# A change to a kernel

A Trainium2 kernel in raw Bass. Each change is traced through the code before it is run; then its result is given, and at the end why.

## The kernel

This version passes the check below.

~~~python
from contextlib import ExitStack
import concourse.bass as bass
from concourse import mybir
from concourse.alu_op_type import AluOpType as ALU
F32 = mybir.dt.float32
F32R = mybir.dt.float32r
I32 = mybir.dt.int32
ACT = mybir.ActivationFunctionType
P = 128
TILES = 4
HALVES = 2
ROWS = 8
RING = 8
COVER = {"cols": 1.0, "zt": 1.0, "h1": 0.25, "h2": 0.25, "y": 0.25}
COVER_STAGE = 2.5
LEAD = 7
SLOTS = 32
QUAD = 4
BANK = 512
HOT = 5
def build(nc, dense_t, ids, hot_ids, tables, hot_tables, w1, b1, w2, b2, w3, out):
    nf = len(tables)
    nh = len(hot_tables)
    feats = nf + nh + 1
    batch = dense_t.shape[1]
    n_super = TILES * P
    n_half = n_super // HALVES
    tiles_half = TILES // HALVES
    supers = batch // n_super
    groups = P // QUAD
    assert n_super // QUAD == P and batch % n_super == 0 and 2 * n_half == BANK
    pairs = feats * (feats - 1) // 2
    kz = 117
    n_kz = pairs // kz
    assert kz * n_kz == pairs
    d1, d2 = w1.shape[1], w2.shape[1]
    m1, m2 = d1 // P, d2 // P
    hot_rows = hot_tables[0].shape[0]
    kh = hot_rows // ROWS
    assert kh <= P and all(t.shape[0] == hot_rows for t in hot_tables)
    turn_groups = [list(range(f, min(f + 4, nf))) for f in range(0, nf, 4)]
    n_turn = len(turn_groups)
    fills_half = nh + tiles_half * n_turn
    per_fill = BANK // (QUAD * feats)
    n_gram = groups // per_fill
    assert n_gram * per_fill == groups
    gram_half = tiles_half * n_gram
    groups_half = tiles_half * groups
    pair_start = [q * feats - q * (q + 1) // 2 for q in range(feats)]
    col_groups = [list(range(q, min(q + 4, feats - 1))) for q in range(0, feats - 1, 4)]
    n_cols = len(col_groups)
    tail = ([("cols", g) for g in range(n_cols)] + [("zt", k) for k in range(n_kz)]
            + [("h1", m) for m in range(m1)] + [("h2", m) for m in range(m2)] + [("y", 0)])
    tail_count = {kind: len([1 for key in tail if key[0] == kind]) for kind in ("cols", "zt", "h1", "h2", "y")}
    tail_bank = {key: j % 2 for j, key in enumerate(tail)}
    tail_nth = {key: j // 2 for j, key in enumerate(tail)}
    tail_per = [len([j for j in range(len(tail)) if j % 2 == b]) for b in range(2)]
    parts = {"cols": 1, "zt": 1, "h1": n_kz + 1, "h2": m1, "y": 1}
    tail_steps = [("tail", key, part) for key in tail for part in range(parts[key[0]])]
    items = HALVES * nh
    chunks = items * ROWS
    assert items % 2 == 0 and nh >= 5
    def chunk_steps(at):
        step = [("chunk", at)]
        if (at + LEAD - 1) % (2 * ROWS) == 0:
            step.append(("ids", (at + LEAD) // (2 * ROWS)))
        return step
    early = 2 * ROWS
    first_steps = [("ids", 0)] + [step for at in range(early) for step in chunk_steps(at)]
    def plan(first, last):
        steps = []
        for half in range(HALVES):
            tail_half = [] if first and half == 0 else [(*step, half) for step in tail_steps]
            turns = [[("turn", half * tiles_half + k, g) for g in range(n_turn)] for k in range(tiles_half)]
            n = nh * ROWS - early
            tail_at = [0.0]
            for _, key, part, *_ in tail_half:
                ends = part == parts[key[0]] - 1 and key[1] == tail_count[key[0]] - 1
                tail_at.append(tail_at[-1] + (COVER_STAGE if ends else COVER[key[0]]))
            scale = 1.1 * n / tail_at[-1] if tail_half else 0
            turn_at = [(i * (n // ROWS) // n_turn + 1) * ROWS - 1 for i in range(n_turn)]
            for i in range(n):
                steps += [step for step, at in zip(tail_half, tail_at) if i - 1 < at * scale <= i]
                steps += chunk_steps(half * nh * ROWS + early + i)
                steps += [turn for turn, at in zip(turns[0], turn_at) if at == i]
            steps += [step for step, at in zip(tail_half, tail_at) if at * scale > n - 1]
            assert len([s for s in steps if s[0] == "tail" and s[3] == half]) == len(tail_half)
            m = half * gram_half
            for i in range(n_gram):
                steps += turns[1][i * n_turn // n_gram:(i + 1) * n_turn // n_gram]
                steps.append(("gram", m + i))
            m += n_gram
            at = (half + 1) * nh * ROWS
            for i in range(n_gram):
                steps.append(("gram", m + i))
                if half == 0 or not last:
                    for c in range(i * early // n_gram, (i + 1) * early // n_gram):
                        steps += chunk_steps(at + c)
            steps.append(("xt free",))
        return [step for step in steps if not last or step != ("ids", items // 2)]
    fill_steps = [("hot", s[1] // ROWS) if s[0] == "chunk" else s for s in first_steps + plan(True, True)
                  if s[0] == "turn" or (s[0] == "chunk" and s[1] % ROWS == 0)]
    fill_no = {step: n for n, step in enumerate(fill_steps)}
    fills = len(fill_steps)
    assert fills == HALVES * fills_half
    with ExitStack() as ctx:
        def sb(name, shape, dt=F32):
            return ctx.enter_context(nc.sbuf_tensor(name, shape, dt))
        def psum(name, shape):
            return ctx.enter_context(nc.psum_tensor(name, shape, F32))
        def sem(name):
            return ctx.enter_context(nc.semaphore(name))
        ident = sb("ident", [P, P])
        ids_sb = [sb(f"ids_sb{k}", [P, nf], I32) for k in range(TILES)]
        raw = [sb(f"raw{k}", [P, nf, P]) for k in range(TILES)]
        xt = sb("xt", [P, n_half, SLOTS])
        dense_sb = sb("dense_sb", [P, batch])
        hot_hi = sb("hot_hi", [P, nh, ROWS, P], F32R)
        hot_lo = sb("hot_lo", [P, nh, ROWS, P], F32R)
        ids_row = sb("ids_row", [nh, batch], F32R)
        pick = sb("pick", [nh, nh, P], F32R)
        row_no = sb("row_no", [P, ROWS])
        onehot = sb("onehot", [P, RING, n_half], F32R)
        gram = sb("gram", [P, groups_half, feats])
        z = sb("z", [P, QUAD, pairs])
        zt_hi = sb("zt_hi", [P, n_kz, n_half], F32R)
        zt_lo = sb("zt_lo", [P, n_kz, n_half], F32R)
        h1 = sb("h1", [P, m1, n_half])
        h1_hi = sb("h1_hi", [P, m1, n_half], F32R)
        h1_lo = sb("h1_lo", [P, m1, n_half], F32R)
        h2 = sb("h2", [P, m2, n_half])
        w1z_hi = sb("w1z_hi", [P, n_kz, d1], F32R)
        w1z_lo = sb("w1z_lo", [P, n_kz, d1], F32R)
        w1d_sb = sb("w1d_sb", [P, d1])
        w2_hi = sb("w2_hi", [P, m1, d2], F32R)
        w2_lo = sb("w2_lo", [P, m1, d2], F32R)
        w3_sb = sb("w3_sb", [P, m2])
        b1_sb = sb("b1_sb", [P, m1])
        b2_sb = sb("b2_sb", [P, m2])
        hot_in = [buf[0:kh, n * ROWS:(n + 1) * ROWS, :].rearrange("p a b -> p (a b)")
                  for buf, count in ((raw[3], 2), (raw[2], 2), (raw[1], 2)) for n in range(count)]
        assert len(hot_in) >= nh
        ids_row_in = xt[0:nh, :, :].rearrange("j b f -> j (b f)")[:, 0:batch].bitcast(I32)
        w1z_in = gram[:, :, :].rearrange("p g q -> p (g q)")[0:kz, 0:n_kz * d1]
        w2_in = z[:, :, :].rearrange("p s c -> p (s c)")[:, 0:m1 * d2]
        pick_in = z[0:nh, :, :].rearrange("j s c -> j (s c)")[:, 0:nh * P]
        x_ps = [psum(f"x_ps{b}", [P, BANK]) for b in range(3)]
        ids_ps = psum("ids_ps", [P, 2, n_half])
        gram_ps = [psum(f"gram_ps{b}", [P, BANK]) for b in range(2)]
        tail_ps = [psum(f"tail_ps{b}", [P, BANK]) for b in range(2)]
        slots_opened = sem("slots_opened")
        slot_ids_opened = sem("slot_ids_opened")
        ids_opened = sem("ids_opened")
        stages_opened = sem("stages_opened")
        ids_in = [sem(f"ids_in{k}") for k in range(TILES)]
        rows_in = [[sem(f"rows_in{k}_{g}") for g in range(n_turn)] for k in range(TILES)]
        hot_landed = [sem(f"hot_landed{j}") for j in range(nh)]
        ids_row_landed = sem("ids_row_landed")
        dense_in = sem("dense_in")
        weights_in = sem("weights_in")
        weights_rounded = sem("weights_rounded")
        weights_split = sem("weights_split")
        zt_rounded = sem("zt_rounded")
        h1_rounded = sem("h1_rounded")
        h1_split = sem("h1_split")
        ident_ready = sem("ident_ready")
        consts_ready = sem("consts_ready")
        hot_rounded = sem("hot_rounded")
        hot_split = sem("hot_split")
        ids_row_ready = sem("ids_row_ready")
        xt_cleared = sem("xt_cleared")
        ids_full = sem("ids_full")
        chunk_ready = sem("chunk_ready")
        chunk_used = sem("chunk_used")
        turn_full = [sem(f"turn_full{k}") for k in range(TILES)]
        x_copied = sem("x_copied")
        dense_copied = sem("dense_copied")
        gram_full = sem("gram_full")
        gram_act = sem("gram_act")
        gram_dve = sem("gram_dve")
        tail_full = {kind: sem(f"{kind}_full") for kind in tail_count}
        tail_copied = [sem(f"tail_copied{b}") for b in range(2)]
        y_stored = sem("y_stored")
        block = ctx.enter_context(nc.Block())
        def reach(eng, which, value):
            if not isinstance(value, int) or value > 0:
                eng.wait_ge(which, value)
        def gram_copy(eng, copy, done, quads, T, m):
            eng.wait_ge(gram_full, T * (HALVES * gram_half) + (m + 1))
            if m % gram_half == 0:
                reach(eng, tail_full["cols"], T * (HALVES * n_cols) + m // gram_half * n_cols)
            for s in quads:
                rows = slice(32 * s, 32 * s + 32)
                src = gram_ps[m % 2][rows, 0:per_fill * QUAD * feats].rearrange(
                    "p (g c) -> p g c", g=per_fill)[:, :, s * feats:(s + 1) * feats]
                last = copy(gram[rows, per_fill * (m % gram_half):per_fill * (m % gram_half + 1), :], src)
            last.then_inc(done, 1)
        def counted(T, half, per_half, more):
            return T * (HALVES * per_half) + ((half - 1) * per_half + more)
        def tail_copy(eng, copy, T, half, key):
            kind, j = key
            bank = tail_bank[key]
            ps = tail_ps[bank]
            eng.wait_ge(tail_full[kind], counted(T, half, tail_count[kind], j + 1))
            if kind == "cols":
                for c, q in enumerate(col_groups[j]):
                    src = ps[0:groups_half, c * P:(c + 1) * P].rearrange("g (s p) -> g s p", s=QUAD)[:, :, q + 1:feats]
                    last = copy(z[0:groups_half, :, pair_start[q]:pair_start[q] + feats - 1 - q], src)
            elif kind == "zt":
                src = ps[0:kz, 0:n_half].rearrange("p (s g) -> p g s", s=QUAD)
                nc.scalar.copy(zt_hi[0:kz, j, :].rearrange("p (g s) -> p g s", s=QUAD), src).then_inc(zt_rounded, 1)
                return
            elif kind == "h1":
                first = nc.scalar.activation(h1[:, j, :], ps[:, 0:n_half], ACT.Relu, bias=b1_sb[:, j:j + 1])
                first.then_inc(tail_copied[bank], 1)
                eng.wait_ge(tail_copied[bank], counted(T, half, tail_per[bank], tail_nth[key] + 1))
                nc.scalar.copy(h1_hi[:, j, :], h1[:, j, :]).then_inc(h1_rounded, 1)
                return
            elif kind == "h2":
                last = nc.scalar.activation(h2[:, j, :], ps[:, 0:n_half], ACT.Relu, bias=b2_sb[:, j:j + 1])
            else:
                last = nc.scalar.copy(dense_sb[0:1, bass.ds(counted(T, half, n_half, 0), n_half)], ps[0:1, 0:n_half])
            last.then_inc(tail_copied[bank], 1)
        def last_by_vector(key):
            return key[0] == "cols" and tail_bank[key] == 1
        def tail_split(dve, T, half, key):
            kind, j = key
            bank = tail_bank[key]
            if kind == "zt":
                dve.wait_ge(zt_rounded, counted(T, half, n_kz, j + 1))
                src = tail_ps[bank][0:kz, 0:n_half].rearrange("p (s g) -> p g s", s=QUAD)
                hi, lo = (part[0:kz, j, :].rearrange("p (g s) -> p g s", s=QUAD) for part in (zt_hi, zt_lo))
                nc.vector.tensor_tensor(lo, src, hi.bitcast(F32), ALU.subtract).then_inc(tail_copied[bank], 1)
            elif kind == "h1":
                dve.wait_ge(h1_rounded, counted(T, half, m1, j + 1))
                nc.vector.tensor_tensor(h1_lo[:, j, :], h1[:, j, :], h1_hi[:, j, :].bitcast(F32),
                                        ALU.subtract).then_inc(h1_split, 1)
        @block.sync
        def _(sp):
            for k in range(TILES):
                sp.dma_start(ids_sb[k][:, :], ids[:, k, :]).then_inc(ids_in[k], 16)
            sp.dma_start(ids_row_in, hot_ids).then_inc(ids_row_landed, 16)
            for j in range(nh):
                sp.dma_start(hot_in[j], hot_tables[j].rearrange("(p c) d -> p (c d)", c=ROWS)).then_inc(
                    hot_landed[j], 16)
            sp.dma_start(dense_sb[:, :], dense_t).then_inc(dense_in, 16)
            sp.dma_start(w1z_in.rearrange("p (k n) -> p k n", k=n_kz),
                         w1[0:pairs, :].rearrange("(k p) n -> p k n", p=kz)).then_inc(weights_in, 16)
            sp.dma_start(w1d_sb[:, :], w1[pairs:pairs + P, :]).then_inc(weights_in, 16)
            sp.dma_start(w3_sb[:, :], w3).then_inc(weights_in, 16)
            sp.dma_start(b1_sb[:, :], b1).then_inc(weights_in, 16)
            sp.dma_start(b2_sb[:, :], b2).then_inc(weights_in, 16)
            sp.wait_ge(ids_row_ready, 2)
            sp.dma_start(w2_in.rearrange("p (k n) -> p k n", k=m1),
                         w2.rearrange("(k p) n -> p k n", p=P)).then_inc(weights_in, 16)
            with sp.Fori(1, supers) as T:
                for k in range(TILES):
                    sp.wait_ge(turn_full[k], T * n_turn)
                    sp.sem_inc(slot_ids_opened, 1)
                    sp.dma_start(ids_sb[k][:, :], ids[:, bass.ds(T * TILES + k, 1), :].rearrange(
                        "p o f -> p (o f)")).then_inc(ids_in[k], 16)
        @block.gpsimd
        def _(pool):
            nc.gpsimd.memset(ident[:, :], 0.0).then_inc(consts_ready, 1)
            nc.gpsimd.memset(pick_in, 0.0).then_inc(consts_ready, 1)
            pool.wait_ge(consts_ready, 2)
            nc.gpsimd.affine_select(out=ident[:, :], in_=ident[:, :], compare_op=ALU.not_equal, fill=1.0, base=0,
                                    pattern=[[-1, P]], channel_multiplier=1).then_inc(ident_ready, 1)
            pick3 = pick_in.rearrange("j (k p) -> j k p", k=nh)
            nc.gpsimd.affine_select(out=pick3, in_=pick3, compare_op=ALU.not_equal, fill=1.0, base=0,
                                    pattern=[[-1, nh], [0, P]], channel_multiplier=1).then_inc(consts_ready, 1)
            nc.gpsimd.iota(row_no[:, :], pattern=[[1, ROWS]], base=0, channel_multiplier=ROWS,
                           allow_small_or_imprecise_dtypes=True).then_inc(consts_ready, 1)
            def gathers(T):
                for k in range(TILES):
                    pool.wait_ge(ids_in[k], (T + 1) * 16)
                    reach(pool, turn_full[k], T * n_turn)
                    if isinstance(T, int) and k > 0:
                        pool.wait_ge(hot_split, nh)
                    pool.sem_inc(slots_opened, 1)
                    for g, fs in enumerate(turn_groups):
                        for f in fs:
                            nc.gpsimd.indirect_dma_start(
                                out=raw[k][:, f, :], out_offset=None, in_=tables[f],
                                in_offset=bass.IndirectOffsetOnAxis(ap=ids_sb[k][:, f:f + 1], axis=0),
                            ).then_inc(rows_in[k][g], 16)
            gathers(0)
            with pool.Fori(1, supers) as T:
                gathers(T)
        @block.tensor
        def _(pe):
            def x_free(T, n):
                reach(pe, x_copied, T * fills + (n - (len(x_ps) - 1) if n > 0 else 0))
                return x_ps[n % len(x_ps)]
            def turn_rows(T, k, g):
                pe.wait_ge(rows_in[k][g], (T + 1) * (16 * len(turn_groups[g])))
                ps = x_free(T, fill_no["turn", k, g])
                for c, f in enumerate(turn_groups[g]):
                    last = nc.tensor.transpose(ps[:, c * P:(c + 1) * P], raw[k][:, f, :], ident[:, :])
                last.then_inc(turn_full[k], 1)
            def hot_ids_spread(T, pair):
                reach(pe, chunk_ready, T * chunks + pair * 2 * ROWS)
                pe.sem_inc(ids_opened, 1)
                for i in range(2):
                    half, j = divmod(2 * pair + i, nh)
                    last = nc.tensor.matmul(ids_ps[:, i, :], pick[:, j, :],
                                            ids_row[:, bass.ds(T * n_super + half * n_half, n_half)],
                                            start=True, stop=True)
                last.then_inc(ids_full, 1)
            def hot_chunk(T, at):
                item, c = divmod(at, ROWS)
                half, j = divmod(item, nh)
                n = fill_no["hot", item]
                ps = (x_free(T, n) if c == 0 else x_ps[n % len(x_ps)])[:, 0:n_half]
                if isinstance(T, int) and T == 0 and half == 0 and c == 0:
                    pe.wait_ge(hot_split, j + 1)
                pe.wait_ge(chunk_ready, T * chunks + (at + 1))
                for table in (hot_hi, hot_lo):
                    last = nc.tensor.matmul(ps, table[0:kh, j, c, :], onehot[0:kh, at % RING, :],
                                            start=(c == 0 and table is hot_hi), stop=(c == ROWS - 1 and table is hot_lo))
                last.then_inc(chunk_used, 1)
            def products(T, m):
                for done in (gram_act, gram_dve):
                    reach(pe, done, T * (HALVES * gram_half) + (m - 1))
                for g in range(per_fill):
                    b = ((m % gram_half) * per_fill + g) * QUAD
                    col = g * QUAD * feats
                    last = nc.tensor.matmul(gram_ps[m % 2][:, col:col + QUAD * feats],
                                            xt[:, b:b + QUAD, :].rearrange("p b f -> p (b f)"),
                                            xt[:, b:b + QUAD, 0:feats], start=True, stop=True)
                last.then_inc(gram_full, 1)
            def tail_has(kind, T, half):
                for b in range(2):
                    nth = [tail_nth[key] for key in tail if key[0] == kind and tail_bank[key] == b]
                    if nth:
                        pe.wait_ge(tail_copied[b], counted(T, half, tail_per[b], max(nth) + 1))
            def tail_step(T, key, part, half):
                kind, j = key
                bank = tail_bank[key]
                ps = tail_ps[bank]
                if part == 0:
                    if j == 0:
                        if kind == "cols":
                            for done in (gram_act, gram_dve):
                                pe.wait_ge(done, counted(T, half, gram_half, gram_half))
                        elif kind == "h2":
                            pe.wait_ge(h1_split, counted(T, half, m1, m1))
                        else:
                            tail_has({"zt": "cols", "h1": "zt", "y": "h2"}[kind], T, half)
                    reach(pe, tail_copied[bank], counted(T, half, tail_per[bank], tail_nth[key]))
                    if kind in ("cols", "zt"):
                        pe.sem_inc(stages_opened, 1)
                if kind == "cols":
                    for c, q in enumerate(col_groups[j]):
                        last = nc.tensor.transpose(ps[0:groups_half, c * P:(c + 1) * P], gram[:, :, q], ident[:, :])
                elif kind == "zt":
                    for s in range(QUAD):
                        last = nc.tensor.transpose(ps[0:kz, s * groups_half:(s + 1) * groups_half],
                                                   z[0:groups_half, s, j * kz:(j + 1) * kz],
                                                   ident[0:groups_half, 0:groups_half])
                elif kind == "h1":
                    w = slice(j * P, (j + 1) * P)
                    if part == 0:
                        last = nc.tensor.matmul(ps[:, 0:n_half], w1d_sb[:, w],
                                                dense_sb[:, bass.ds(counted(T, half, n_half, 0), n_half)],
                                                start=True, stop=False)
                    else:
                        k = part - 1
                        for n, (a, b) in enumerate(((w1z_hi, zt_hi), (w1z_hi, zt_lo), (w1z_lo, zt_hi))):
                            last = nc.tensor.matmul(ps[:, 0:n_half], a[0:kz, k, w], b[0:kz, k, :],
                                                    start=False, stop=(part == n_kz and n == 2))
                elif kind == "h2":
                    for n, (a, b) in enumerate(((w2_hi, h1_hi), (w2_hi, h1_lo), (w2_lo, h1_hi))):
                        last = nc.tensor.matmul(ps[:, 0:n_half], a[:, part, j * P:(j + 1) * P], b[:, part, :],
                                                start=(part == 0 and n == 0), stop=(part == m1 - 1 and n == 2))
                else:
                    for c in range(m2):
                        last = nc.tensor.matmul(ps[0:1, 0:n_half], w3_sb[:, c:c + 1], h2[:, c, :],
                                                start=(c == 0), stop=(c == m2 - 1))
                if part == parts[kind] - 1:
                    last.then_inc(tail_full[kind], 1)
            def walk(T, steps):
                for kind, *what in steps:
                    if kind == "ids":
                        hot_ids_spread(T + what[0] // (items // 2), what[0] % (items // 2))
                    elif kind == "chunk":
                        hot_chunk(T + what[0] // chunks, what[0] % chunks)
                    elif kind == "turn":
                        turn_rows(T, *what)
                    elif kind == "tail":
                        tail_step(T, *what)
                    elif kind == "gram":
                        half, first = divmod(what[0], gram_half)
                        if first % n_gram == 0:
                            k = half * tiles_half + first // n_gram
                            pe.wait_ge(x_copied, T * fills + (fill_no["turn", k, n_turn - 1] + 1))
                            pe.wait_ge(dense_copied, T * HALVES + (half + 1))
                        products(T, *what)
            pe.wait_ge(ident_ready, 1)
            pe.wait_ge(ids_row_ready, 2)
            walk(0, first_steps)
            pe.wait_ge(weights_in, 6 * 16)
            pe.wait_ge(weights_split, 2)
            pe.wait_ge(dense_in, 16)
            walk(0, plan(True, False))
            with pe.Fori(1, supers - 1) as T:
                walk(T, plan(False, False))
            walk(supers - 1, plan(False, True))
            for _, key, part in tail_steps:
                tail_step(supers, key, part, 0)
        @block.scalar
        def _(act):
            copy = nc.scalar.copy
            def hot_copy(T, at):
                T, at = T + at // chunks, at % chunks
                half, j = divmod(at // ROWS, nh)
                act.wait_ge(chunk_used, T * chunks + (at + 1))
                copy(xt[:, :, nf + j], x_ps[fill_no["hot", at // ROWS] % len(x_ps)][:, 0:n_half]).then_inc(x_copied, 1)
                if j == 0:
                    copy(xt[:, :, nf + nh], dense_sb[:, bass.ds(T * n_super + half * n_half, n_half)]
                         ).then_inc(dense_copied, 1)
            def walk(T, steps):
                waiting, grams = [], 0
                for kind, *what in steps:
                    if kind == "chunk":
                        at = what[0]
                        if at % ROWS == ROWS - 1:
                            if at // ROWS % nh < early // ROWS and at >= early:
                                waiting.append(at)
                            else:
                                hot_copy(T, at)
                    elif kind == "xt free":
                        for m, at in enumerate(waiting):
                            if m == 0:
                                act.wait_ge(gram_full, T * (HALVES * gram_half) + grams)
                            hot_copy(T, at)
                        waiting = []
                    elif kind == "turn":
                        k, g = what
                        fs = turn_groups[g]
                        act.wait_ge(turn_full[k], T * n_turn + (g + 1))
                        n = fill_no["turn", k, g]
                        b = (k % tiles_half) * P
                        src = x_ps[n % len(x_ps)][:, 0:len(fs) * P].rearrange("p (f b) -> p b f", b=P)
                        copy(xt[:, b:b + P, fs[0]:fs[-1] + 1], src).then_inc(x_copied, 1)
                    elif kind == "tail":
                        key, part, half = what
                        if part == parts[key[0]] - 1:
                            tail_copy(act, copy, T, half, key)
                    elif kind == "gram":
                        gram_copy(act, copy, gram_act, (0, 1), T, *what)
                        grams = what[0] + 1
            for j in range(nh):
                act.wait_ge(hot_landed[j], 16)
                copy(hot_hi[0:kh, j, :, :].rearrange("p c d -> p (c d)"), hot_in[j]).then_inc(hot_rounded, 1)
            act.wait_ge(xt_cleared, 1)
            act.wait_ge(dense_in, 16)
            walk(0, first_steps)
            act.wait_ge(weights_in, 6 * 16)
            for hi, rows, src in ((w1z_hi, kz, w1z_in), (w2_hi, P, w2_in)):
                copy(hi[0:rows, :, :].rearrange("p k n -> p (k n)"), src).then_inc(weights_rounded, 1)
            act.wait_ge(weights_split, 2)
            walk(0, plan(True, False))
            with act.Fori(1, supers - 1) as T:
                walk(T, plan(False, False))
            walk(supers - 1, plan(False, True))
            for key in tail:
                if not last_by_vector(key):
                    tail_copy(act, copy, supers, 0, key)
            act.wait_ge(tail_copied[0], supers * HALVES * tail_per[0])
            act.dma_start(out, dense_sb[0:1, :]).then_inc(y_stored, 16)
            act.wait_ge(y_stored, 16)
        @block.vector
        def _(dve):
            copy = nc.vector.tensor_copy
            def make_chunk(T, at):
                item, c = divmod(at, ROWS)
                if at % (2 * ROWS) == 0:
                    dve.wait_ge(ids_full, T * (items // 2) + (item // 2 + 1))
                reach(dve, chunk_used, T * chunks + (at + 1 - RING))
                nc.vector.tensor_scalar(onehot[0:kh, at % RING, :], ids_ps[0:kh, item % 2, :],
                                        row_no[0:kh, c:c + 1], None, ALU.is_equal).then_inc(chunk_ready, 1)
            def walk(T, steps):
                for kind, *what in steps:
                    if kind == "chunk":
                        at = what[0] + LEAD
                        if at < chunks or not (isinstance(T, int) and T == supers - 1):
                            make_chunk(T + at // chunks, at % chunks)
                    elif kind == "tail":
                        key, part, half = what
                        if part == parts[key[0]] - 1:
                            tail_split(dve, T, half, key)
                    elif kind == "gram":
                        gram_copy(dve, copy, gram_dve, (2, 3), T, *what)
            dve.wait_ge(ids_row_landed, 16)
            copy(ids_row[:, :], ids_row_in).then_inc(ids_row_ready, 1)
            dve.wait_ge(ids_row_ready, 1)
            nc.vector.memset(xt[:, :, feats:], 0.0).then_inc(xt_cleared, 1)
            dve.wait_ge(consts_ready, 4)
            copy(pick[:, :, :].rearrange("j k p -> j (k p)"), pick_in).then_inc(ids_row_ready, 1)
            for j in range(nh):
                dve.wait_ge(hot_rounded, j + 1)
                nc.vector.tensor_tensor(hot_lo[0:kh, j, :, :].rearrange("p c d -> p (c d)"), hot_in[j],
                                        hot_hi[0:kh, j, :, :].rearrange("p c d -> p (c d)").bitcast(F32),
                                        ALU.subtract).then_inc(hot_split, 1)
            for at in range(LEAD):
                make_chunk(0, at)
            walk(0, first_steps)
            for n, (hi, lo, rows, src) in enumerate(((w1z_hi, w1z_lo, kz, w1z_in), (w2_hi, w2_lo, P, w2_in))):
                dve.wait_ge(weights_rounded, n + 1)
                hi, lo = (part[0:rows, :, :].rearrange("p k n -> p (k n)") for part in (hi, lo))
                nc.vector.tensor_tensor(lo, src, hi.bitcast(F32), ALU.subtract).then_inc(weights_split, 1)
            walk(0, plan(True, False))
            with dve.Fori(1, supers - 1) as T:
                walk(T, plan(False, False))
            walk(supers - 1, plan(False, True))
            for key in tail:
                if last_by_vector(key):
                    tail_copy(dve, copy, supers, 0, key)
                else:
                    tail_split(dve, supers, 0, key)
def kernel(**inputs):
    import numpy as np
    import concourse.bacc as bacc
    from concourse.bass_utils import run_bass_kernel_spmd
    batch, n_tables = inputs["ids"].shape
    rows = [inputs[f"tbl_{f}"].shape[0] for f in range(n_tables)]
    hot = sorted(range(n_tables), key=lambda f: rows[f])[:HOT]
    cold = [f for f in range(n_tables) if f not in hot]
    order = cold + hot + [n_tables]
    start = [i * (n_tables + 1) - i * (i + 1) // 2 for i in range(n_tables + 1)]
    pair_rows = [start[min(a, b)] + abs(a - b) - 1 for n, a in enumerate(order) for b in order[n + 1:]]
    w1 = np.asarray(inputs["W_top1"])
    ids = np.asarray(inputs["ids"])
    arrays = {
        "dense_t": inputs["r_dense_x"].T,
        "ids": ids[:, cold].reshape(batch // P, P, len(cold)).transpose(1, 0, 2),
        "hot_ids": ids[:, hot].T,
        "w1": np.concatenate([w1[pair_rows], w1[len(pair_rows):]]),
        "b1": np.asarray(inputs["b_top1"]).reshape(-1, P).T,
        "w2": inputs["W_top2"],
        "b2": np.asarray(inputs["b_top2"]).reshape(-1, P).T,
        "w3": np.asarray(inputs["W_top3"]).reshape(-1, P).T,
    }
    for f in range(n_tables):
        arrays[f"tbl_{f}"] = inputs[f"tbl_{f}"]
    arrays = {n: np.ascontiguousarray(a) for n, a in arrays.items()}
    nc = bacc.Bacc("TRN2", target_bir_lowering=False, num_devices=1)
    ap = {n: nc.dram_tensor(f"in_{n}", a.shape, mybir.dt.from_np(a.dtype), kind="ExternalInput").ap()
          for n, a in arrays.items()}
    y = nc.dram_tensor("y_out", (1, batch), F32, kind="ExternalOutput").ap()
    build(nc, ap["dense_t"], ap["ids"], ap["hot_ids"], [ap[f"tbl_{f}"] for f in cold], [ap[f"tbl_{f}"] for f in hot],
          ap["w1"], ap["b1"], ap["w2"], ap["b2"], ap["w3"], y)
    r = run_bass_kernel_spmd(nc, [{f"in_{n}": a for n, a in arrays.items()}], core_ids=[0])
    return r.results[0]["y_out"].reshape(batch, 1)
~~~

## The check

Each version is built for the chip and then run in the instruction-level simulator with its race detector on. The run must end, and the outputs must be finite and agree with the reference within bounds. A version can fail by a data race, a semaphore race, a deadlock, NaN or inf, wrong values, a read of memory that it has not written, or a refusal by the build. The simulator fills memory that was never written with NaN and refuses most reads of bytes that still belong to an earlier tile. The race detector takes semaphore waits and drains, with what follows from them, as order. Queue order serves between TensorE's matmuls and transposes, except in the row-tile case below; on another engine it does not order a compute instruction's write after an earlier compute instruction's read, whatever the distance. It also counts as data races, when nothing orders them, two engines on one PSUM bank and 32-partition quadrant, reads included; two matmuls from different row tiles of one tiling mode into one bank and quadrant; and two Pool instructions in which different Q7 cores both read or both write the same 16 partitions, the cores being counted from each operand's start partition. A wait on an engine's compute instruction covers its earlier compute instructions. Most reads of SBUF or PSUM bytes last written under another tensor's name are refused, padding included.

## Change 1, to the kernel above

~~~diff
--- before.py
+++ after.py
@@ -11,9 +11,10 @@
 HALVES = 2
 ROWS = 8
 RING = 8
-COVER = {"cols": 1.0, "zt": 1.0, "h1": 0.25, "h2": 0.25, "y": 0.25}
+COVER = {"cols": 1.0, "zt": 1.0, "h1": 0.2, "h2": 0.15, "y": 0.25}
 COVER_STAGE = 2.5
 LEAD = 7
+SLACK = 1
 SLOTS = 32
 QUAD = 4
 BANK = 512
@@ -55,16 +56,21 @@
     tail_bank = {key: j % 2 for j, key in enumerate(tail)}
     tail_nth = {key: j // 2 for j, key in enumerate(tail)}
     tail_per = [len([j for j in range(len(tail)) if j % 2 == b]) for b in range(2)]
-    parts = {"cols": 1, "zt": 1, "h1": n_kz + 1, "h2": m1, "y": 1}
+    layer = {kind: [("hi", "hi", k) for k in range(n)] + [("lo", "hi", k) for k in range(n)]
+             + [("hi", "lo", k) for k in range(n)] for kind, n in (("h1", n_kz), ("h2", m1))}
+    layer["h1"].insert(0, ("w", "x", 0))
+    parts = {"cols": 1, "zt": 1, "h1": -(-len(layer["h1"]) // 2), "h2": -(-len(layer["h2"]) // 2), "y": 1}
     tail_steps = [("tail", key, part) for key in tail for part in range(parts[key[0]])]
     items = HALVES * nh
     chunks = items * ROWS
     assert items % 2 == 0 and nh >= 5
     def chunk_steps(at):
         step = [("chunk", at)]
-        if (at + LEAD - 1) % (2 * ROWS) == 0:
-            step.append(("ids", (at + LEAD) // (2 * ROWS)))
+        if (at + LEAD - SLACK) % (2 * ROWS) == 0:
+            step.append(("ids", (at + LEAD - SLACK) // (2 * ROWS)))
         return step
+    def made_at(at):
+        return [c for c in range(at, at + LEAD + 1) if at == max(c, c // (2 * ROWS) * (2 * ROWS) + SLACK) - LEAD]
     early = 2 * ROWS
     first_steps = [("ids", 0)] + [step for at in range(early) for step in chunk_steps(at)]
     def plan(first, last):
@@ -123,6 +129,7 @@
         onehot = sb("onehot", [P, RING, n_half], F32R)
         gram = sb("gram", [P, groups_half, feats])
         z = sb("z", [P, QUAD, pairs])
+        zt = sb("zt", [P, n_kz, n_half])
         zt_hi = sb("zt_hi", [P, n_kz, n_half], F32R)
         zt_lo = sb("zt_lo", [P, n_kz, n_half], F32R)
         h1 = sb("h1", [P, m1, n_half])
@@ -138,7 +145,7 @@
         b1_sb = sb("b1_sb", [P, m1])
         b2_sb = sb("b2_sb", [P, m2])
         hot_in = [buf[0:kh, n * ROWS:(n + 1) * ROWS, :].rearrange("p a b -> p (a b)")
-                  for buf, count in ((raw[3], 2), (raw[2], 2), (raw[1], 2)) for n in range(count)]
+                  for buf, count in ((raw[1], 2), (raw[2], 2), (raw[3], 2)) for n in range(count)]
         assert len(hot_in) >= nh
         ids_row_in = xt[0:nh, :, :].rearrange("j b f -> j (b f)")[:, 0:batch].bitcast(I32)
         w1z_in = gram[:, :, :].rearrange("p g q -> p (g q)")[0:kz, 0:n_kz * d1]
@@ -161,6 +168,7 @@
         weights_rounded = sem("weights_rounded")
         weights_split = sem("weights_split")
         zt_rounded = sem("zt_rounded")
+        zt_split = sem("zt_split")
         h1_rounded = sem("h1_rounded")
         h1_split = sem("h1_split")
         ident_ready = sem("ident_ready")
@@ -208,39 +216,39 @@
                     last = copy(z[0:groups_half, :, pair_start[q]:pair_start[q] + feats - 1 - q], src)
             elif kind == "zt":
                 src = ps[0:kz, 0:n_half].rearrange("p (s g) -> p g s", s=QUAD)
-                nc.scalar.copy(zt_hi[0:kz, j, :].rearrange("p (g s) -> p g s", s=QUAD), src).then_inc(zt_rounded, 1)
-                return
+                first = nc.scalar.copy(zt[0:kz, j, :].rearrange("p (g s) -> p g s", s=QUAD), src)
             elif kind == "h1":
                 first = nc.scalar.activation(h1[:, j, :], ps[:, 0:n_half], ACT.Relu, bias=b1_sb[:, j:j + 1])
-                first.then_inc(tail_copied[bank], 1)
-                eng.wait_ge(tail_copied[bank], counted(T, half, tail_per[bank], tail_nth[key] + 1))
-                nc.scalar.copy(h1_hi[:, j, :], h1[:, j, :]).then_inc(h1_rounded, 1)
-                return
             elif kind == "h2":
                 last = nc.scalar.activation(h2[:, j, :], ps[:, 0:n_half], ACT.Relu, bias=b2_sb[:, j:j + 1])
             else:
                 last = nc.scalar.copy(dense_sb[0:1, bass.ds(counted(T, half, n_half, 0), n_half)], ps[0:1, 0:n_half])
-            last.then_inc(tail_copied[bank], 1)
+            if kind in ("zt", "h1"):
+                rows, whole, hi, rounded = (kz, zt, zt_hi, zt_rounded) if kind == "zt" else (P, h1, h1_hi, h1_rounded)
+                first.then_inc(tail_copied[bank], 1)
+                eng.wait_ge(tail_copied[bank], counted(T, half, tail_per[bank], tail_nth[key] + 1))
+                nc.scalar.copy(hi[0:rows, j, :], whole[0:rows, j, :]).then_inc(rounded, 1)
+            else:
+                last.then_inc(tail_copied[bank], 1)
         def last_by_vector(key):
             return key[0] == "cols" and tail_bank[key] == 1
         def tail_split(dve, T, half, key):
             kind, j = key
-            bank = tail_bank[key]
             if kind == "zt":
                 dve.wait_ge(zt_rounded, counted(T, half, n_kz, j + 1))
-                src = tail_ps[bank][0:kz, 0:n_half].rearrange("p (s g) -> p g s", s=QUAD)
-                hi, lo = (part[0:kz, j, :].rearrange("p (g s) -> p g s", s=QUAD) for part in (zt_hi, zt_lo))
-                nc.vector.tensor_tensor(lo, src, hi.bitcast(F32), ALU.subtract).then_inc(tail_copied[bank], 1)
+                nc.vector.tensor_tensor(zt_lo[0:kz, j, :], zt[0:kz, j, :], zt_hi[0:kz, j, :].bitcast(F32),
+                                        ALU.subtract).then_inc(zt_split, 1)
             elif kind == "h1":
                 dve.wait_ge(h1_rounded, counted(T, half, m1, j + 1))
                 nc.vector.tensor_tensor(h1_lo[:, j, :], h1[:, j, :], h1_hi[:, j, :].bitcast(F32),
                                         ALU.subtract).then_inc(h1_split, 1)
         @block.sync
         def _(sp):
-            for k in range(TILES):
-                sp.dma_start(ids_sb[k][:, :], ids[:, k, :]).then_inc(ids_in[k], 16)
+            sp.dma_start(ids_sb[0][:, :], ids[:, 0, :]).then_inc(ids_in[0], 16)
             sp.dma_start(ids_row_in, hot_ids).then_inc(ids_row_landed, 16)
             for j in range(nh):
+                if 0 < j < TILES:
+                    sp.dma_start(ids_sb[j][:, :], ids[:, j, :]).then_inc(ids_in[j], 16)
                 sp.dma_start(hot_in[j], hot_tables[j].rearrange("(p c) d -> p (c d)", c=ROWS)).then_inc(
                     hot_landed[j], 16)
             sp.dma_start(dense_sb[:, :], dense_t).then_inc(dense_in, 16)
@@ -276,7 +284,7 @@
                     pool.wait_ge(ids_in[k], (T + 1) * 16)
                     reach(pool, turn_full[k], T * n_turn)
                     if isinstance(T, int) and k > 0:
-                        pool.wait_ge(hot_split, nh)
+                        pool.wait_ge(hot_split, min(2 * k, nh))
                     pool.sem_inc(slots_opened, 1)
                     for g, fs in enumerate(turn_groups):
                         for f in fs:
@@ -343,10 +351,12 @@
                         if kind == "cols":
                             for done in (gram_act, gram_dve):
                                 pe.wait_ge(done, counted(T, half, gram_half, gram_half))
+                        elif kind == "h1":
+                            pe.wait_ge(zt_rounded, counted(T, half, n_kz, n_kz))
                         elif kind == "h2":
-                            pe.wait_ge(h1_split, counted(T, half, m1, m1))
+                            pe.wait_ge(h1_rounded, counted(T, half, m1, m1))
                         else:
-                            tail_has({"zt": "cols", "h1": "zt", "y": "h2"}[kind], T, half)
+                            tail_has({"zt": "cols", "y": "h2"}[kind], T, half)
                     reach(pe, tail_copied[bank], counted(T, half, tail_per[bank], tail_nth[key]))
                     if kind in ("cols", "zt"):
                         pe.sem_inc(stages_opened, 1)
@@ -358,21 +368,26 @@
                         last = nc.tensor.transpose(ps[0:kz, s * groups_half:(s + 1) * groups_half],
                                                    z[0:groups_half, s, j * kz:(j + 1) * kz],
                                                    ident[0:groups_half, 0:groups_half])
-                elif kind == "h1":
+                elif kind in layer:
+                    products_of = layer[kind]
                     w = slice(j * P, (j + 1) * P)
-                    if part == 0:
-                        last = nc.tensor.matmul(ps[:, 0:n_half], w1d_sb[:, w],
-                                                dense_sb[:, bass.ds(counted(T, half, n_half, 0), n_half)],
-                                                start=True, stop=False)
-                    else:
-                        k = part - 1
-                        for n, (a, b) in enumerate(((w1z_hi, zt_hi), (w1z_hi, zt_lo), (w1z_lo, zt_hi))):
-                            last = nc.tensor.matmul(ps[:, 0:n_half], a[0:kz, k, w], b[0:kz, k, :],
-                                                    start=False, stop=(part == n_kz and n == 2))
-                elif kind == "h2":
-                    for n, (a, b) in enumerate(((w2_hi, h1_hi), (w2_hi, h1_lo), (w2_lo, h1_hi))):
-                        last = nc.tensor.matmul(ps[:, 0:n_half], a[:, part, j * P:(j + 1) * P], b[:, part, :],
-                                                start=(part == 0 and n == 0), stop=(part == m1 - 1 and n == 2))
+                    for n in range(2 * part, min(2 * part + 2, len(products_of))):
+                        a, b, k = products_of[n]
+                        if b == "lo" and k == 0 and j == 0:
+                            if kind == "h1":
+                                pe.wait_ge(zt_split, counted(T, half, n_kz, n_kz))
+                            else:
+                                pe.wait_ge(h1_split, counted(T, half, m1, m1))
+                        if b == "x":
+                            weights, moving = w1d_sb[:, w], dense_sb[:, bass.ds(counted(T, half, n_half, 0), n_half)]
+                        elif kind == "h1":
+                            weights = {"hi": w1z_hi, "lo": w1z_lo}[a][0:kz, k, w]
+                            moving = {"hi": zt_hi, "lo": zt_lo}[b][0:kz, k, :]
+                        else:
+                            weights = {"hi": w2_hi, "lo": w2_lo}[a][:, k, w]
+                            moving = {"hi": h1_hi, "lo": h1_lo}[b][:, k, :]
+                        last = nc.tensor.matmul(ps[:, 0:n_half], weights, moving,
+                                                start=(n == 0), stop=(n == len(products_of) - 1))
                 else:
                     for c in range(m2):
                         last = nc.tensor.matmul(ps[0:1, 0:n_half], w3_sb[:, c:c + 1], h2[:, c, :],
@@ -388,6 +403,9 @@
                     elif kind == "turn":
                         turn_rows(T, *what)
                     elif kind == "tail":
+                        if isinstance(T, int) and T == 0 and what == [tail[0], 0, 1]:
+                            pe.wait_ge(weights_in, 6 * 16)
+                            pe.wait_ge(weights_split, 2)
                         tail_step(T, *what)
                     elif kind == "gram":
                         half, first = divmod(what[0], gram_half)
@@ -399,8 +417,6 @@
             pe.wait_ge(ident_ready, 1)
             pe.wait_ge(ids_row_ready, 2)
             walk(0, first_steps)
-            pe.wait_ge(weights_in, 6 * 16)
-            pe.wait_ge(weights_split, 2)
             pe.wait_ge(dense_in, 16)
             walk(0, plan(True, False))
             with pe.Fori(1, supers - 1) as T:
@@ -448,6 +464,11 @@
                         if part == parts[key[0]] - 1:
                             tail_copy(act, copy, T, half, key)
                     elif kind == "gram":
+                        if isinstance(T, int) and T == 0 and what[0] == 0:
+                            act.wait_ge(weights_in, 6 * 16)
+                            for hi, rows, src in ((w1z_hi, kz, w1z_in), (w2_hi, P, w2_in)):
+                                copy(hi[0:rows, :, :].rearrange("p k n -> p (k n)"), src).then_inc(weights_rounded, 1)
+                            act.wait_ge(weights_split, 2)
                         gram_copy(act, copy, gram_act, (0, 1), T, *what)
                         grams = what[0] + 1
             for j in range(nh):
@@ -456,10 +477,6 @@
             act.wait_ge(xt_cleared, 1)
             act.wait_ge(dense_in, 16)
             walk(0, first_steps)
-            act.wait_ge(weights_in, 6 * 16)
-            for hi, rows, src in ((w1z_hi, kz, w1z_in), (w2_hi, P, w2_in)):
-                copy(hi[0:rows, :, :].rearrange("p k n -> p (k n)"), src).then_inc(weights_rounded, 1)
-            act.wait_ge(weights_split, 2)
             walk(0, plan(True, False))
             with act.Fori(1, supers - 1) as T:
                 walk(T, plan(False, False))
@@ -475,6 +492,11 @@
             copy = nc.vector.tensor_copy
             def make_chunk(T, at):
                 item, c = divmod(at, ROWS)
+                if isinstance(T, int) and T == 0 and item < nh and c == 0:
+                    dve.wait_ge(hot_rounded, item + 1)
+                    nc.vector.tensor_tensor(hot_lo[0:kh, item, :, :].rearrange("p c d -> p (c d)"), hot_in[item],
+                                            hot_hi[0:kh, item, :, :].rearrange("p c d -> p (c d)").bitcast(F32),
+                                            ALU.subtract).then_inc(hot_split, 1)
                 if at % (2 * ROWS) == 0:
                     dve.wait_ge(ids_full, T * (items // 2) + (item // 2 + 1))
                 reach(dve, chunk_used, T * chunks + (at + 1 - RING))
@@ -483,33 +505,30 @@
             def walk(T, steps):
                 for kind, *what in steps:
                     if kind == "chunk":
-                        at = what[0] + LEAD
-                        if at < chunks or not (isinstance(T, int) and T == supers - 1):
-                            make_chunk(T + at // chunks, at % chunks)
+                        for at in made_at(what[0]):
+                            if at < chunks or not (isinstance(T, int) and T == supers - 1):
+                                make_chunk(T + at // chunks, at % chunks)
                     elif kind == "tail":
                         key, part, half = what
                         if part == parts[key[0]] - 1:
                             tail_split(dve, T, half, key)
                     elif kind == "gram":
+                        if isinstance(T, int) and T == 0 and what[0] == 0:
+                            for n, (hi, lo, rows, src) in enumerate(((w1z_hi, w1z_lo, kz, w1z_in), (w2_hi, w2_lo, P, w2_in))):
+                                dve.wait_ge(weights_rounded, n + 1)
+                                hi, lo = (part[0:rows, :, :].rearrange("p k n -> p (k n)") for part in (hi, lo))
+                                nc.vector.tensor_tensor(lo, src, hi.bitcast(F32), ALU.subtract).then_inc(weights_split, 1)
+                            dve.wait_ge(weights_split, 2)
                         gram_copy(dve, copy, gram_dve, (2, 3), T, *what)
             dve.wait_ge(ids_row_landed, 16)
             copy(ids_row[:, :], ids_row_in).then_inc(ids_row_ready, 1)
             dve.wait_ge(ids_row_ready, 1)
-            nc.vector.memset(xt[:, :, feats:], 0.0).then_inc(xt_cleared, 1)
             dve.wait_ge(consts_ready, 4)
             copy(pick[:, :, :].rearrange("j k p -> j (k p)"), pick_in).then_inc(ids_row_ready, 1)
-            for j in range(nh):
-                dve.wait_ge(hot_rounded, j + 1)
-                nc.vector.tensor_tensor(hot_lo[0:kh, j, :, :].rearrange("p c d -> p (c d)"), hot_in[j],
-                                        hot_hi[0:kh, j, :, :].rearrange("p c d -> p (c d)").bitcast(F32),
-                                        ALU.subtract).then_inc(hot_split, 1)
             for at in range(LEAD):
                 make_chunk(0, at)
+            nc.vector.memset(xt[:, :, feats:], 0.0).then_inc(xt_cleared, 1)
             walk(0, first_steps)
-            for n, (hi, lo, rows, src) in enumerate(((w1z_hi, w1z_lo, kz, w1z_in), (w2_hi, w2_lo, P, w2_in))):
-                dve.wait_ge(weights_rounded, n + 1)
-                hi, lo = (part[0:rows, :, :].rearrange("p k n -> p (k n)") for part in (hi, lo))
-                nc.vector.tensor_tensor(lo, src, hi.bitcast(F32), ALU.subtract).then_inc(weights_split, 1)
             walk(0, plan(True, False))
             with dve.Fori(1, supers - 1) as T:
                 walk(T, plan(False, False))
~~~

### Trace

1. The diff, in order.
- Constants: COVER for h1 and h2 changes, and SLACK = 1 is new.
- `layer` lists the h1 and h2 matmuls, and `parts` now pairs them.
- `chunk_steps` uses SLACK; `made_at` says which onehot chunk DVE makes at which step.
- New buffer `zt` [P, n_kz, n_half] F32; `hot_in` order becomes raw[1], raw[2], raw[3]; new semaphore `zt_split`.
- `tail_copy`: zt goes PSUM to zt to zt_hi on ScalarE. `tail_split`: zt_lo now comes from SBUF.
- Sync: ids_sb loads are spread among the hot loads. Pool: `hot_split` wait is min(2k, nh).
- PE: h1 waits zt_rounded, h2 waits h1_rounded, the split waits move to the first "lo" product, and the weights waits move to the first tail step.
- ACT and DVE: the weight rounding and splitting move to gram 0; the hot split moves into `make_chunk`; the xt memset moves after the first seven chunks.

2. Sizes. nh = 5. pairs = 351 = 3·117 fits feats = 27, so nf = 21, n_turn = 6, n_kz = 3. chunks = 80 and n_half = 256. The staging views bound d1 by 1728/3 = 576, and d1 = 512 gives m1 = 4; d2 = 256 then fits 1404/4. These dims and the batch are not printed. `zt` adds 3072 B per partition. At those dims the rest sums to about 184 KB plus 8·batch; the batch is unprinted, so the total cannot be closed, though at 2048 about 9 KiB remains of 208 KiB.

3. Do SLACK and `made_at` drop or duplicate a chunk? Old ids step: (at+6) % 16 == 0, so at = 10, pair 17//16 = 1. New: the same at, pair 16//16 = 1. `made_at(0)`: c = 7 only. `made_at(9)`: c = 16 would need 17−7 = 10, so the list is empty. `made_at(10)`: c = 16 and c = 17. `made_at(11)`: c = 18. Chunks 0..6 come from `range(LEAD)`. At step 73 nothing is made and at 74 chunks 80, 81; in the last super `at < chunks` stops them. Each chunk is made once, in order.

4. Can chunk 16 stall? DVE at step 10 waits ids_full 2. PE issues it after chunk 10 and chunk_ready ≥ 16, and chunk 15 was made at step 8. So PE reaches it without chunk 16. The ring slot wait is chunk_used ≥ 9, met by chunk 8. The ids_ps rewrite follows chunk_ready 16, so every DVE read of that bank precedes it.

5. Hot split in `make_chunk`. It fires at T = 0 for chunks 0, 8, 16, 24, 32, giving hot_split 1..5, each behind `dve.wait_ge(hot_rounded, item + 1)`. PE's first chunk of an item waits hot_split j+1, and DVE splits before it makes that chunk's onehot. ACT rounds all five tables before any other wait than hot_landed, so no circle arises there.

6. Staging under the gathers. Tables 0, 1 sit in raw[1], 2, 3 in raw[2], 4 in raw[3]. Waits are 2, 4, min(6,5) = 5. Each hot_split value follows the DVE read and, through hot_rounded, the ACT read. Does a turn need a gather held back too long? Half 0 in the loop transposes tile 0, which has no hot_split wait; tile 1 comes after chunk 39, by which time DVE has passed chunk 32. The ids_sb loads for j = 1, 2, 3 still cover tiles 1..3.

7. The xt memset. ids_row_in lies in xt; its DVE read is finished by `dve.wait_ge(ids_row_ready, 1)`, still ahead of the memset. ACT writes xt only after `xt_cleared`. The seven chunks before it need ids_full 1 and hot_rounded 1, neither of which needs xt_cleared. Slots 27..31 are therefore cleared before any gram reads them.

8. Weights staged in gram and z. At T = 0, gram 0, ACT waits weights_in 96, rounds both, and waits weights_split 2 before its gram copy. DVE waits weights_rounded 1 and 2, splits, then waits weights_split 2 before its own gram copy. That closes both its own write after read and ACT's. z is written only by later tail copies. The w2 load still waits ids_row_ready 2, after pick_in was read. Each side's wait depends only on the loads, on earlier plan steps and on the two sides' work in this step, where ACT rounds both before it waits for the split. PE's condition `what == [tail[0], 0, 1]` matches the first tail step, since T = 0 half 0 has no tail; it precedes every use of w1z, w1d, w2 and w3.

9. Accumulation groups. h1: 1 + 9 = 10 matmuls, five parts, start at n = 0 and stop at n = 9. h2: 12 matmuls, six parts, stop at n = 11. `last.then_inc` sits on the last part, so tail_full counts are unchanged. Products are hi·hi, lo·hi, hi·lo, the same set as before.

10. Are zt_hi and zt_lo ready? h1 j = 0 waits zt_rounded for all three. The first zt_lo product is n = 7, and it waits zt_split for all three; PE's queue carries that to j > 0. h2 likewise: h1_rounded first, h1_split at n = 8. DVE's tail_split lies at the zt key's step, earlier in the plan than either wait.

11. The removed PE wait `tail_has("zt")`. h1 j = 0 is tail index 10, bank 0, nth 5, and `reach(tail_copied[0], ...5)` covers 0, 2, 4, 6, 8; j = 1 on bank 1 waits for 1, 3, 5, 7, 9. DVE no longer reads the zt banks.

12. tail_copied's incrementers. In the final tail DVE increments bank 1 for cols 1, 3, 5, then ACT for zt at index 7. PE transposes index 7 only after count 3 on that bank, and ACT waits tail_full, so ACT's self-wait of 4 cannot be met by a stray increment.

13. Reuse of zt in the next half. Could ACT overwrite zt while DVE still subtracts? ACT's write waits tail_full zt, whose PE transposes come after PE's zt_split wait in the previous h1. ACT's own earlier read is covered through zt_rounded, which DVE and PE waited on. zt_hi and zt_lo are rewritten after the later tail_full, which covers the earlier h1 matmuls, as PSUM writes and matmul completion keep program order in the Trainium skill's TensorE page. h1, h1_hi and h1_lo follow the same path through the h2 waits.

14. Operands. zt rows 0..116 are all written through the (g s) view, then read plainly; ACT writes F32R and DVE reads two SBUF inputs both at partition 0. Python names resolve; `part` in DVE's generator is local.

15. Nothing found breaks. The riskiest new access is ACT's rewrite of `zt` beside DVE's subtraction, closed by `pe.wait_ge(zt_split, counted(T, half, n_kz, n_kz))`. The residual doubts are the unprinted batch for space and a missed ordering. The forecast is a pass.

Verdict before the run: it passes the check (chance of passing: 86 in 100).

### Result

The version passed the check.

## Why change 1 passed

A near version failed with a data race:

~~~text
RaceCondition: Single-core race (core 0)
WRITE(gram) without proper synchronization with prior op READ(gram) which is DVE instruction #56, but this WRITE is only synchronized with DVE instructions through #48.
Prior Instruction I-4995 : DVE TensorTensor wait:S[weights_rounded]>=1 out=[dt.float32r@w1z_lo_set:[[1536, 117], [1, 1536]]] in=[dt.float32@gram_set:[[1728, 117], [1, 1536]], dt.float32@w1z_hi_set:[[1536, 117], [1, 1536]]] op=AluOpType.subtract  update:S[weights_split]++1
Current Instruction I-4999 : DVE TensorCopy wait:S[gram_full]>=1 out=[dt.float32@gram_set+110592:[[1728, 32], [1, 108]]] in=[dt.float32@gram_ps0_set+32822:[[512, 32], [108, 4], [1, 27]]] 
~~~

From that version to this one:

~~~diff
--- before.py
+++ after.py
@@ -519,4 +519,5 @@
                                 hi, lo = (part[0:rows, :, :].rearrange("p k n -> p (k n)") for part in (hi, lo))
                                 nc.vector.tensor_tensor(lo, src, hi.bitcast(F32), ALU.subtract).then_inc(weights_split, 1)
+                            dve.wait_ge(weights_split, 2)
                         gram_copy(dve, copy, gram_dve, (2, 3), T, *what)
             dve.wait_ge(ids_row_landed, 16)
~~~

The easiest place to break is `gram`. It first holds the staged `w1z_in`, and DVE's own gram copies later overwrite it.

Before the change, PE waited `pe.wait_ge(weights_split, 2)` ahead of `walk(0, plan(True, False))`. Any `gram_full` that DVE waited for therefore followed both subtractions. The change moves that PE wait to the first tail step, after the first half's grams, so `gram_full` no longer carries that order. It also places the subtractions directly before gram 0's copy on DVE.

The added `dve.wait_ge(weights_split, 2)` restores the order. The near version differs only by lacking this line. Its message pairs I-4995, the subtraction that reads 117 partitions × 1536 elements of `gram`, with I-4999, a TensorCopy writing `gram` from partition 64 (110592 / 1728) under only `S[gram_full]>=1`. DVE was known finished through #48, while the read is #56.

The deciding rule is the check's: on an engine other than TensorE, queue order does not order a compute instruction's write after an earlier compute instruction's read. ACT's copies into `gram` have their own `act.wait_ge(weights_split, 2)`.

On a chip. No chip run of this version is shown, and a pass in the simulator leaves that open.

The trace in hindsight. The forecast was right. Step 8 decided it: it named the DVE wait on `weights_split` and said that it closes DVE's "own write after read", which is exactly the pair in the near version's message. It did not say why the wait had become necessary, namely that PE's moved wait no longer stands behind `gram_full`. The message's 1536 elements per partition confirm d1 = 512 from step 2, which the page had not printed. The pass settles that step's open space total as far as the build goes. The batch itself remains unprinted.

To carry over. When a wait on one engine is moved later, check which other engines relied on it through that engine's semaphores. Here a DVE copy over a staging buffer that DVE had just read needed its own wait once `gram_full` stopped implying `weights_split`.
